# A change to a kernel

A Trainium2 kernel in raw Bass. Each change is traced through the code before it is run; then its result is given, and at the end why.

## The inputs

The reference program's inputs, by name, type and shape:

~~~text
x: float32 [32, 56, 256]
ctx_2048: float32 [32, 1500, 256]
mask_BxS2_ik0: int32 [32, 1500]
g_xattn: float32 [1]
g_ffn: float32 [1]
L0_xattn_Wq: float32 [256, 256]
L0_xattn_bq: float32 [256]
L0_xattn_Wk: float32 [256, 256]
L0_xattn_bk: float32 [256]
L0_xattn_Wv: float32 [256, 256]
L0_xattn_bv: float32 [256]
L0_xattn_Wo: float32 [256, 256]
L0_xattn_bo: float32 [256]
L0_xattn_ln_gamma: float32 [256]
L0_xattn_ln_beta: float32 [256]
L0_xattn_residual_scale: float32 []
L0_ffn_w_router: float32 [256, 8]
L0_ffn_w_fc: float32 [8, 256, 256]
L0_ffn_w_proj: float32 [8, 256, 256]
~~~

## The kernel

This version passes the check below. Parts that the changes do not touch are left out, as marked.

~~~python
import concourse.bass as bass
from concourse import mybir
from contextlib import ExitStack
B, S, D, T = 32, 56, 256, 1500
NH, HD = 16, 16
P = 128
KD = D // P
TC = 125
GC = 4
TG = TC * GC
NG = T // TG
NC = NG * GC
TOK = B * S
NT = TOK // P
NP = B // 2
PW = 2 * S
PG = 2 * NG
PC = 2 * NC
RT = 12
ST = 4
HS = NH // ST
HW = HS * HD
NE = 8
FT = 256
NF = TOK // FT
VW = HD + 1
PB = 4
UN = PC // 2
NW = 2 * NE
NB = 4
CST = (P, P, NE, HS, KD, KD)
EPS = 1e-5
EXP_HI = 5.184705528587072e21
EXP_LO = 1.9287498479639178e-22
BIG = 3.0e38
FAR = 1.0e30
SCALE = HD ** -0.5
RES_SCALE_MAX = 0.3
def gated_cross_attention_moe(nc, a, x1_dram, out):
    fp32, fp32r, i32 = mybir.dt.float32, mybir.dt.float32r, mybir.dt.int32
    ALU = mybir.AluOpType
    ACT = mybir.ActivationFunctionType
    AX = mybir.AxisListType
    with ExitStack() as ctx:
        def sem(name):
            return ctx.enter_context(nc.semaphore(name))
        def sb(name, shape, dt=fp32, scope=ctx):
            return scope.enter_context(nc.sbuf_tensor(name, shape, dt))
        def plain(ap):
            return ap.bitcast(fp32)
        def wait(eng, s, value):
            if not isinstance(value, int) or value > 0:
                eng.wait_ge(s, value)
        def step(f, e):
            return f * NE + e if isinstance(f, int) else None
        yT_hi = sb("yT_hi", [P, KD, TOK], fp32r)
        yT_lo = sb("yT_lo", [P, KD, TOK], fp32r)
# ... lines 58 to 86 left out
        att = ExitStack()
        wk_hi = sb("wk_hi", [P, KD, D], fp32r, scope=att)
        wk_lo = sb("wk_lo", [P, KD, D], fp32r, scope=att)
        wv_hi = sb("wv_hi", [P, KD, D], fp32r, scope=att)
        wv_lo = sb("wv_lo", [P, KD, D], fp32r, scope=att)
        wq = sb("wq", [P, KD, D], scope=att)
        m_bias = sb("m_bias", [P, B * NC], scope=att)
        xnT = sb("xnT", [P, KD, PW], scope=att)
        qT = sb("qT", [P, KD, PW], scope=att)
        raw = sb("raw", [P, 2, KD, TG], scope=att)
        c_hi = sb("c_hi", [P, 2, KD, TG], fp32r, scope=att)
        c_lo = sb("c_lo", [P, 2, KD, TG], fp32r, scope=att)
        kh = sb("kh", [P, 2, KD, TG], fp32r, scope=att)
        kl = sb("kl", [P, 2, KD, TG], fp32r, scope=att)
        vst = sb("vst", [P, 2, GC, NH, VW], scope=att)
        q_rnd = sb("q_rnd", [P, KD, S], fp32r, scope=att)
# ... lines 103 to 130 left out
        sc_ps = ctx.enter_context(nc.psum_tensor("sc_ps", [P, 4, 512], fp32))
        k_ps = ctx.enter_context(nc.psum_tensor("k_ps", [P, KD, 512], fp32))
        v_ps = ctx.enter_context(nc.psum_tensor("v_ps", [P, 512], fp32))
        o_ps = ctx.enter_context(nc.psum_tensor("o_ps", [P, 512], fp32))
        side_ps = k_ps[:, 0, :]
        logit_ps = [k_ps[:, 1, :], o_ps[:, :]]
        first_side = sc_ps[:, 0, :]
        first_v = [v_ps[:, :], sc_ps[:, 3, :]]
        cst_in = sem("cst_in")
        row_in = sem("row_in")
        mask_in = sem("mask_in")
        wk_in = sem("wk_in")
        wq_in = sem("wq_in")
        wv_in = sem("wv_in")
        wo_in = sem("wo_in")
        ones_done = sem("ones_done")
        o_clear = sem("o_clear")
        whi_done = sem("whi_done")
        wlo_done = sem("wlo_done")
        m_ready = sem("m_ready")
        tanh_done = sem("tanh_done")
        scale_done = sem("scale_done")
        wr_split = sem("wr_split")
        raw_in = [sem(f"raw_in{i}") for i in range(2)]
        ctx_hi = sem("ctx_hi")
        ctx_split = sem("ctx_split")
        kproj_done = sem("kproj_done")
        vproj_done = sem("vproj_done")
        k_hi = sem("k_hi")
        k_lo = sem("k_lo")
        v_evac = sem("v_evac")
        q_step = sem("q_step")
        q_ready = sem("q_ready")
        scores_done = sem("scores_done")
        exp_done = sem("exp_done")
        clip_done = sem("clip_done")
        pv_done = sem("pv_done")
        o_evac = sem("o_evac")
        sum_split = sem("sum_split")
        sel_done = sem("sel_done")
        xq_in = sem("xq_in")
        xn_done = sem("xn_done")
        xt_done = sem("xt_done")
        xT_done = sem("xT_done")
        qp_done = sem("qp_done")
        qT_done = sem("qT_done")
        xr_in = sem("xr_in")
        xb_done = sem("xb_done")
        sum_done = sem("sum_done")
        sum_evac = sem("sum_evac")
# ... lines 181 to 212 left out
        def bcast(ap, n):
            return ap.partition_broadcast(n)
        @block.sync
        def _(sp):
            sp.dma_start(raw[:, 0, :, :], a["ctxT"][0]).then_inc(raw_in[0], 16)
            sp.dma_start(cst[:, :], a["cst"]).then_inc(cst_in, 16)
            sp.dma_start(wv[:, :, :], a["wv"]).then_inc(wv_in, 16)
            sp.dma_start(mask_i[0:TC, :], a["mask"]).then_inc(mask_in, 16)
            sp.dma_start(raw[:, 1, :, :], a["ctxT"][1]).then_inc(raw_in[1], 16)
            sp.dma_start(wr[:, :, :], a["wr"]).then_inc(wr_split, 16)
            sp.dma_start(wo[:, :, :], a["wo"]).then_inc(wo_in, 16)
            def load_group(n, s):
                wait(sp, ctx_split, KD * (n - 1))
                sp.dma_start(raw[:, s, :, :], a["ctxT"][bass.ds(n, 1)].squeeze(0)).then_inc(raw_in[s], 16)
            def pack(i):
                sp.wait_ge(norm_done, i + 1)
                for q in range(ST):
                    sp.dma_start(rec[q * 32 + HD:q * 32 + 2 * HD, 0:ST:2, :],
                                 rec[q * 32:q * 32 + HD, 1:ST:2, :]).then_inc(packed, 16)
            for n in range(2, PG):
                load_group(n, n % 2)
            for q in range(PG):
                load_group(PG + q, q % 2)
            with sp.Fori(2, NP) as i:
                for q in range(PG):
                    load_group(i * PG + q, q % 2)
                    if q == 0:
                        pack(i - 2)
            pack(NP - 2)
            sp.wait_ge(pv_done, B * NC)
            for part, (t0, t1, pairs) in enumerate(((0, 2, NP - 1), (2, RT, NP - 1), (RT, NT, NP))):
                sp.wait_ge(x1_out, 16 * pairs)
                sp.dma_start(acc[:, t0:t1, :], x1_dram[t0 * P:t1 * P, :].rearrange("(t p) d -> p t d", p=P))\
                    .then_inc(acc_in[part], 16)
                if part == 0:
                    pack(NP - 1)
            for f in range(NF):
# ... lines 250 to 253 left out
        def _(pool):
# ... lines 255 to 257 left out
            def inv_std(ln, i):
                pool.wait_ge(var_done[ln], i + 1)
                pool.tensor_tensor(rstd[ln][0:PW, :], var_e[ln][0:PW, :], mhalf[0:PW, :], ALU.pow)\
                    .then_inc(rstd_done[ln], 1)
            def x_plus_beta(i):
                pool.wait_ge(xr_in, 16 * i + 16)
                pool.tensor_tensor(xr[0:PW, :], xr[0:PW, :], bet[0:PW, :], ALU.add).then_inc(xb_done, 1)
            def expert_lo(i):
                pool.wait_ge(wehi_done, i + 1)
                pool.tensor_tensor(we_lo[:, bass.ds(i, 1), :, :].squeeze(1), w_raw[:, :, :],
                                   plain(we_hi[:, bass.ds(i, 1), :, :].squeeze(1)), ALU.subtract).then_inc(welo_done, 1)
            def pair(i, first=False, final=False):
                expert_lo(i)
                if not final:
                    inv_std(0, i + 1)
                if not first:
                    x_plus_beta(i - 1)
                    inv_std(1, i - 1)
                    inv_std(2, i - 1)
            inv_std(0, 0)
            pool.wait_ge(scale_done, 4)
            pair(0, first=True)
            with pool.Fori(1, NP - 1) as i:
                pair(i)
            pair(NP - 1, final=True)
            def h_low(f):
                for e in range(NE):
                    u = f * NE + e
                    at = step(f, e)
                    pool.wait_ge(hhi_done, u + 1)
                    pool.tensor_tensor(h_lo[:, e % NB, :, :], h_sq[:, e % 2, :, :], plain(h_hi[:, e % NB, :, :]),
                                       ALU.subtract).then_inc(hlo_done, 1)
                    if at == 5:
                        x_plus_beta(NP - 1)
                        inv_std(1, NP - 1)
                    if at == 6:
                        inv_std(2, NP - 1)
# ... lines 295 to 298 left out
        def _(pe):
            def mm3(ps, w_h, w_l, m_h, m_l, first, last):
                pe.matmul(ps, w_h, m_h, start=first, stop=False)
                pe.matmul(ps, w_h, m_l, start=False, stop=False)
                return pe.matmul(ps, w_l, m_h, start=False, stop=last)
            def k_proj(n, m, s, side=None):
                if m == 0:
                    pe.wait_ge(ctx_split, KD * (n + 1))
                if side:
                    wait(pe, *side)
                wait(pe, k_lo, KD * (n - 1) + m + 1)
                ws = slice(m * P, (m + 1) * P)
                for k in range(KD):
                    last = mm3(k_ps[:, m, 0:TG], wk_hi[:, k, ws], wk_lo[:, k, ws], c_hi[:, s, k, :], c_lo[:, s, k, :],
                               k == 0, k == KD - 1)
                last.then_inc(kproj_done, 1)
            def v_proj(n, half, s):
                v_bank = first_v[half] if isinstance(n, int) and n == 0 else v_ps
                if v_bank is v_ps:
                    wait(pe, v_evac, 2 * n + half)
                for j in range(2):
                    cs = slice((2 * half + j) * TC, (2 * half + j + 1) * TC)
                    for k in range(KD):
                        last = mm3(v_bank[0:TC, j * D:(j + 1) * D], c_hi[:, s, k, cs], c_lo[:, s, k, cs],
                                   wv_hi[:, k, :], wv_lo[:, k, :], k == 0, k == KD - 1)
                last.then_inc(vproj_done, 1)
            def scores(i, c):
                n = i * PC + c
                b, g = c // NC, c // GC
                if c % NC == 0:
                    pe.wait_ge(q_ready, 4 * i + 2 * b + 2)
                if c % GC == 0:
                    pe.wait_ge(k_lo, KD * (i * PG + g + 1))
                wait(pe, exp_done, n - 1)
                cs = slice(c % GC * TC, (c % GC + 1) * TC)
                for m in range(KD):
                    for term, (k, q) in enumerate(((kh, q_hi), (kh, q_lo), (kl, q_hi))):
                        for r in range(2):
                            rows = slice(r * HW, (r + 1) * HW)
                            last = pe.matmul(sc_ps[0:TC, 2 * (c % 2) + r, m * HS * S:(m + 1) * HS * S],
                                             k[rows, g % 2, m, cs], q[rows, b, m, :, :], start=term == 0, stop=term == 2)
                last.then_inc(scores_done, 1)
            def pv(i, c):
                n = i * PC + c
                if c % NC == 0:
                    wait(pe, o_evac, 2 * i + c // NC)
                if c % 2 == 0:
                    pe.wait_ge(v_evac, i * UN + c // 2 + 1)
                    pe.wait_ge(clip_done, n + 2)
                for h in range(NH):
                    col, q = divmod(h, ST)
                    at = (h // HS % 2 * KD + h // (2 * HS)) * HS + h % HS
                    last = pe.matmul(o_ps[q * 32:q * 32 + VW, col * S:(col + 1) * S], vst[0:TC, c // GC % 2, c % GC, h, :],
                                     prob[0:TC, c % PB, at * S:(at + 1) * S], start=(c % NC == 0 and col == 0),
                                     stop=(c % NC == NC - 1), skip_group_check=True)
                last.then_inc(pv_done, 1)
            def x_transpose(i, bank=side_ps):
                pe.wait_ge(xn_done, i + 1)
                for k in range(KD):
                    last = pe.transpose(bank[:, k * PW:(k + 1) * PW], xn[0:PW, k * P:(k + 1) * P], ident[0:PW, 0:PW])
                last.then_inc(xt_done, 1)
            def q_proj(i, bank=side_ps):
                pe.wait_ge(xT_done, i + 1)
                for m in range(KD):
                    for k in range(KD):
                        last = pe.matmul(bank[:, m * PW:(m + 1) * PW], wq[:, k, m * P:(m + 1) * P], xnT[:, k, :],
                                         start=(k == 0), stop=(k == KD - 1))
                last.then_inc(qp_done, 1)
            def spread_sums(i):
                pe.wait_ge(sum_split, 4 * i + 4)
                pe.matmul(side_ps[:, 0:ST * PW], sumsel_r[:, :], sum_hi[:, :, :], start=True, stop=False)
                pe.matmul(side_ps[:, 0:ST * PW], sumsel_r[:, :], sum_lo[:, :, :], start=False, stop=True).then_inc(sum_done, 1)
            def out_proj(i):
                pe.wait_ge(packed, 16 * ST * (i + 1))
                for k in range(KD):
                    last = pe.matmul(side_ps[0:PW, 0:D], rec[:, 2 * k, :], wo[:, k, :], start=(k == 0), stop=(k == KD - 1))
                last.then_inc(op_done, 1)
            def y_transpose(i):
                pe.wait_ge(y_done, i + 1)
                for k in range(KD):
                    last = pe.transpose(side_ps[:, k * PW:(k + 1) * PW], dlt[0:PW, k * P:(k + 1) * P], ident[0:PW, 0:PW])
                last.then_inc(yt_done, 1)
            def router(part, t):
                ts = slice(t * P, (t + 1) * P)
                both = logit_ps[part][:, t * 2 * NE:(t + 1) * 2 * NE]
                pe.matmul(both, yT_hi[:, 0, ts], wr_2[:, 0, :, :], start=True, stop=False, skip_group_check=True)
                for k in range(KD):
                    pe.matmul(both[:, 0:NE], yT_lo[:, k, ts], wr_2[:, k, 0, :], start=False, stop=False, skip_group_check=True)
                pe.matmul(both, yT_hi[:, 1, ts], wr_2[:, 1, :, :], start=False, stop=True, skip_group_check=True)\
                    .then_inc(lg_done, 1)
            def pair(i, first=False, final=False):
                freed = {}
                if not first:
                    freed.update({0: (ylo_done, i), 2: (sum_evac, i), 8: (dlt_evac, i)})
                if not final:
                    freed.update({4: (xT_done, i + 2), 6: (qT_done, i + 2)})
                for u in range(UN):
                    q, half = divmod(u, 2)
                    n = i * PG + q + 1
                    more = not (final and q == PG - 1)
                    scores(i, 2 * u)
                    if first and u == 0:
                        pe.wait_ge(v_evac, 2)
                    scores(i, 2 * u + 1)
                    if more:
                        k_proj(n, half, (q + 1) % 2, freed.get(u))
                        v_proj(n, half, (q + 1) % 2)
                        if half == 1:
                            pe.wait_ge(k_lo, KD * n + 1)
                    if u == 1 and not first:
                        spread_sums(i - 1)
                    if u == 3 and not final:
                        x_transpose(i + 1)
                    if u == 5 and not final:
                        q_proj(i + 1)
                    if u == 7 and not first:
                        out_proj(i - 1)
                    if u == 10 and final:
                        pe.wait_ge(ylo_done, NP - 1)
                        pe.wait_ge(wr_split, 18)
                        pe.wait_ge(k_lo, KD * B * NG)
                        for t in range(RT):
                            router(0, t)
                    if u == 11 and not first:
                        y_transpose(i - 1)
                    if first and u == 1:
                        pe.wait_ge(o_clear, 1)
                    if not (first and u == 0):
                        for d in (2, 1):
                            pv(*((i, 2 * u - d) if u > 0 else (i - 1, PC - d)))
            pe.wait_ge(cst_in, 16)
            x_transpose(0, first_side)
            pe.wait_ge(wq_in, 16)
            q_proj(0, first_side)
            pe.wait_ge(wlo_done, 1)
            k_proj(0, 0, 0)
            k_proj(0, 1, 0)
            pe.wait_ge(wlo_done, 2)
            for half in range(2):
                v_proj(0, half, 0)
            pair(0, first=True)
            pe.wait_ge(wo_in, 16)
            pe.wait_ge(sel_done, 1)
            for i in range(1, NP - 1):
                pair(i)
            pair(NP - 1, final=True)
            def fc(f, e):
                u = f * NE + e
                wait(pe, relu_done, u - 1)
                for m in range(KD):
                    ws = slice(m * P, (m + 1) * P)
                    for k in range(KD):
                        last = mm3(sc_ps[:, e % 2, m * FT:(m + 1) * FT], we_hi[:, 2 * e, k, ws], we_lo[:, 2 * e, k, ws],
                                   yT_hi[:, k, bass.ds(f * FT, FT)], yT_lo[:, k, bass.ds(f * FT, FT)], k == 0, k == KD - 1)
                last.then_inc(fc_done, 1)
            def proj(f, e):
                u = f * NE + e
                pe.wait_ge(hlo_done, u + 1)
                wait(pe, acc_done, 2 * u - 2)
                for t in range(2):
                    ts = slice(t * P, (t + 1) * P)
                    for k in range(KD):
                        last = mm3(sc_ps[:, 2 + e % 2, t * D:(t + 1) * D], h_hi[:, e % NB, k, ts], h_lo[:, e % NB, k, ts],
                                   we_hi[:, 2 * e + 1, k, :], we_lo[:, 2 * e + 1, k, :], k == 0, k == KD - 1)
                last.then_inc(y2_done, 1)
            def experts(f, first=False):
                for e in range(NE):
# ... lines 466 to 477 left out
                    if at == 9:
                        y_transpose(NP - 1)
                    if at == 12:
                        pe.wait_ge(ylo_done, NP + 1)
                        for t in range(RT, NT):
                            router(1, t)
            pe.wait_ge(welo_done, NW)
            pe.wait_ge(exp_done, B * NC - 1)
            fc(0, 0)
            for d in (2, 1):
                pv(NP - 1, PC - d)
            experts(0, first=True)
            experts(1)
            with pe.Fori(2, NF) as f:
                experts(f)
            proj(NF - 1, NE - 2)
            proj(NF - 1, NE - 1)
        @block.scalar
        def _(act):
            def k_hi_evac(n, m, s):
                act.wait_ge(kproj_done, KD * n + m + 1)
                if m == 0:
                    wait(act, scores_done, GC * (n - 1))
                act.activation(kh[:, s, m, :], k_ps[:, m, 0:TG], ACT.Identity, bias=bk[:, m:m + 1]).then_inc(k_hi, 1)
            def ctx_high(n, s, count):
                act.wait_ge(raw_in[s], 16 * count)
                wait(act, vproj_done, 2 * (n - 1))
                act.activation(c_hi[:, s, :, :], raw[:, s, :, :], ACT.Copy).then_inc(ctx_hi, 1)
            def exps(i, c):
                n = i * PC + c
                act.wait_ge(scores_done, n + 1)
                wait(act, pv_done, n - PB + 1)
                act.activation(prob[0:TC, c % PB, :].rearrange("p (c n) -> p c n", c=2),
                               sc_ps[0:TC, 2 * (c % 2):2 * (c % 2) + 2, 0:NH * S // 2], ACT.Exp,
                               scale=SCALE, bias=m_bias[0:TC, bass.ds(n, 1)]).then_inc(exp_done, 1)
            def x_transposed(i, bank=side_ps):
                act.wait_ge(xt_done, i + 1)
                wait(act, qp_done, i)
                act.activation(xnT[:, :, :], bank[:, 0:KD * PW].rearrange("p (k n) -> p k n", k=KD),
                               ACT.Copy).then_inc(xT_done, 1)
            def sums_spread(i):
                act.wait_ge(sum_done, i + 1)
                wait(act, op_done, i)
                act.activation(rec[:, :, :], side_ps[:, 0:ST * PW].rearrange("p (c n) -> p c n", c=ST),
                               ACT.Copy).then_inc(sum_evac, 1)
            def y_transposed(i):
                act.wait_ge(yt_done, i + 1)
                act.activation(yT_hi[:, :, bass.ds(i * PW, PW)], side_ps[:, 0:KD * PW].rearrange("p (k n) -> p k n", k=KD),
                               ACT.Copy).then_inc(yhi_done, 1)
            def load_matrix(i):
                wait(act, welo_done, i)
                act.dma_start(w_raw[:, :, :], a["we"][bass.ds(i, 1)].squeeze(0)).then_inc(wraw_in, 16)
            def expert_hi(i):
                act.wait_ge(wraw_in, 16 * i + 16)
                act.activation(we_hi[:, bass.ds(i, 1), :, :].squeeze(1), w_raw[:, :, :], ACT.Copy).then_inc(wehi_done, 1)
            def load_xq(i):
                wait(act, xn_done, i)
                act.dma_start(xq[0:PW, :], a["x"][bass.ds(i * PW, PW), :]).then_inc(xq_in, 16)
            def load_xr(i):
                wait(act, x1_done, i)
                act.dma_start(xr[0:PW, :], a["x"][bass.ds(i * PW, PW), :]).then_inc(xr_in, 16)
            def store_x1(i):
                act.wait_ge(x1_done, i + 1)
                act.dma_start(x1_dram[bass.ds(i * PW, PW), :], x1[0:PW, :]).then_inc(x1_out, 16)
            def second_of_two(part):
                cols = slice(0, RT) if part == 0 else slice(RT, NT)
                act.wait_ge(diff_done, part + 1)
                act.activation(e21[:, cols], e21[:, cols], ACT.Exp).then_inc(e21_done, 1)
            def pair(i, first=False, final=False):
                for u in range(UN):
                    q, half = divmod(u, 2)
                    if u == 0 and not final:
                        load_xq(i + 1)
                    if u == 10:
                        if not first:
                            store_x1(i - 1)
                        load_xr(i)
                        if not final:
                            load_matrix(i + 1)
                    if half == 0 and not (final and q >= PG - 2):
                        ctx_high(i * PG + q + 2, q % 2, i * NG + q // 2 + 2)
                    exps(i, 2 * u)
                    exps(i, 2 * u + 1)
                    if not (final and q == PG - 1):
                        k_hi_evac(i * PG + q + 1, half, (q + 1) % 2)
                    if u == 1:
                        if not first:
                            sums_spread(i - 1)
                        expert_hi(i)
                    if u == 3 and not final:
                        x_transposed(i + 1)
                    if u == 11 and not first:
                        y_transposed(i - 1)
                    if u == 11 and final:
                        second_of_two(0)
            act.dma_start(xq[0:PW, :], a["x"][0:PW, :]).then_inc(xq_in, 16)
            act.dma_start(wk[:, :, :], a["wk"]).then_inc(wk_in, 16)
            act.dma_start(wq[:, :, :], a["wq"]).then_inc(wq_in, 16)
            act.dma_start(rowv[:, :], bcast(a["rows"], P)).then_inc(row_in, 16)
            ctx_high(0, 0, 1)
            x_transposed(0, first_side)
            for src, dst, arrived in ((wk, wk_hi, wk_in), (wv, wv_hi, wv_in)):
                act.wait_ge(arrived, 16)
                act.activation(dst[:, :, :], src[:, :, :], ACT.Copy).then_inc(whi_done, 1)
            ctx_high(1, 1, 1)
            act.wait_ge(row_in, 16)
            act.activation(tg[:, :], gates[:, 0:2], ACT.Tanh).then_inc(tanh_done, 1)
            load_matrix(0)
            act.wait_ge(cst_in, 16)
            for m in range(KD):
                k_hi_evac(0, m, 0)
            act.wait_ge(m_ready, 1)
            pair(0, first=True)
            with act.Fori(1, NP - 1) as i:
                pair(i)
            pair(NP - 1, final=True)
            def hidden(f, first=False):
                for e in range(NE):
# ... lines 596 to 606 left out
                    if at == 0:
                        sums_spread(NP - 1)
                    if at == 7:
                        store_x1(NP - 1)
                    if at == 9:
                        y_transposed(NP - 1)
                    if at == 15:
                        second_of_two(1)
            hidden(0, first=True)
            hidden(1)
            with act.Fori(2, NF) as f:
# ... lines 618 to 620 left out
        def _(dve):
            seq = [0]
            def then(ins):
                seq[0] += 1
                ins.then_inc(dve_seq, 1)
                dve.wait_ge(dve_seq, seq[0])
            def statistics(ln, i, src):
                dve.bn_stats(st6[ln][0:PW, :], src[0:PW, :]).then_inc(ln_step[ln], 1)
                dve.wait_ge(ln_step[ln], 2 * i + 1)
                dve.memset(held[ln][:, :], 0.0)
                dve.bn_aggr(mv[ln][0:PW, :], st6[ln][0:PW, :]).then_inc(ln_step[ln], 1)
                dve.wait_ge(ln_step[ln], 2 * i + 2)
                dve.tensor_scalar(var_e[ln][0:PW, :], mv[ln][0:PW, 1:2], EPS, None, ALU.add).then_inc(var_done[ln], 1)
            def normalised(ln, i, dst, src):
                dve.wait_ge(rstd_done[ln], i + 1)
                return dve.tensor_scalar(dst[0:PW, :], src[0:PW, :], mv[ln][0:PW, 0:1], rstd[ln][0:PW, :],
                                         ALU.subtract, ALU.mult)
            def k_lo_evac(n, m, s):
                dve.wait_ge(k_hi, KD * n + m + 1)
                dve.scalar_tensor_tensor(kl[:, s, m, :], k_ps[:, m, 0:TG], bk[:, m:m + 1], plain(kh[:, s, m, :]),
                                         ALU.add, ALU.subtract).then_inc(k_lo, 1)
            def ctx_low(n, k, s):
                dve.wait_ge(ctx_hi, n + 1)
                dve.tensor_tensor(c_lo[:, s, k, :], raw[:, s, k, :], plain(c_hi[:, s, k, :]), ALU.subtract)\
                    .then_inc(ctx_split, 1)
            def v_evac_step(n, half, s):
                v_bank = first_v[half] if isinstance(n, int) and n == 0 else v_ps
                dve.wait_ge(vproj_done, 2 * n + half + 1)
                wait(dve, pv_done, (n - 2) * GC + 2 * half + 2)
                shape = [TC, 2, NH, HD]
                dve.tensor_tensor(vst[0:TC, s, 2 * half:2 * half + 2, :, 0:HD],
                                  v_bank[0:TC, :].rearrange("p (j h d) -> p j h d", j=2, h=NH),
                                  bv[0:TC, :].rearrange("p (h d) -> p h d", h=NH).unsqueeze(1).to_broadcast(shape),
                                  ALU.add).then_inc(v_evac, 1)
            def q_evac(i, bank=side_ps):
                dve.wait_ge(qp_done, i + 1)
                wait(dve, q_step, 4 * i)
                dve.tensor_tensor(qT[:, :, :], bank[:, 0:KD * PW].rearrange("p (m n) -> p m n", m=KD),
                                  bq[:, :].unsqueeze(2).to_broadcast([P, KD, PW]), ALU.add).then_inc(qT_done, 1)
            def q_split(i, b):
                n = 2 * i + b
                src = qT[:, :, b * S:(b + 1) * S]
                dve.wait_ge(qT_done, i + 1)
                wait(dve, q_ready, 2 * n)
                dve.tensor_copy(q_rnd[:, :, :], src).then_inc(q_step, 1)
                dve.wait_ge(q_step, 2 * n + 1)
                dve.tensor_tensor(q_rem[:, :, :], src, plain(q_rnd[:, :, :]), ALU.subtract).then_inc(q_step, 1)
            def q_high(i, b):
                n = 2 * i + b
                dve.wait_ge(q_step, 2 * n + 2)
                wait(dve, scores_done, NC * (n - 1))
                q_diagonal(q_hi, b, plain(q_rnd[:, :, :]))
            def q_low(i, b):
                dve.wait_ge(q_step, 2 * (2 * i + b) + 2)
                q_diagonal(q_lo, b, q_rem[:, :, :])
            def q_diagonal(dst, b, part):
                shape = [P, KD, HS, S]
                dve.tensor_tensor(dst[:, b, :, :, :], part.unsqueeze(2).to_broadcast(shape),
                                  hmask[:, :].unsqueeze(1).unsqueeze(3).to_broadcast(shape), ALU.mult).then_inc(q_ready, 1)
            def o_evac_step(i, b):
                dve.wait_ge(pv_done, NC * (2 * i + b + 1))
                if b == 0:
                    wait(dve, norm_done, i)
                dve.tensor_copy(ctxo[:, :, b * S:(b + 1) * S],
                                o_ps[:, 0:ST * S].rearrange("p (c n) -> p c n", c=ST)).then_inc(o_evac, 1)
            def sums_split(i, b):
                n, cols = 2 * i + b, slice(b * S, (b + 1) * S)
                dve.wait_ge(o_evac, n + 1)
                wait(dve, sum_done, i)
                dve.tensor_copy(sum_hi[:, :, cols], ctxo[:, :, cols]).then_inc(sum_split, 1)
                dve.wait_ge(sum_split, 2 * n + 1)
                dve.tensor_tensor(sum_lo[:, :, cols], ctxo[:, :, cols], plain(sum_hi[:, :, cols]),
                                  ALU.subtract).then_inc(sum_split, 1)
            def inverse(i, col):
                dve.wait_ge(sum_evac, i + 1)
                dve.reciprocal(rec[:, col, :], rec[:, col, :]).then_inc(rec_done, 1)
            def divide(i):
                dve.wait_ge(rec_done, ST * (i + 1))
                dve.tensor_tensor(rec[:, :, :], ctxo[:, :, :], rec[:, :, :], ALU.mult).then_inc(norm_done, 1)
            def delta(i):
                dve.wait_ge(op_done, i + 1)
                dve.scalar_tensor_tensor(dlt[0:PW, :], side_ps[0:PW, 0:D], rs[0:PW, 0:1], bo[0:PW, :],
                                         ALU.mult, ALU.add).then_inc(dlt_evac, 1)
            def delta_statistics(i):
                dve.wait_ge(dlt_evac, i + 1)
                statistics(1, i, dlt)
            def x_after(i):
                normalised(1, i, dlt, dlt).then_inc(x1_step, 1)
                dve.wait_ge(x1_step, 2 * i + 1)
                dve.tensor_tensor(dlt[0:PW, :], dlt[0:PW, :], gam[0:PW, :], ALU.mult).then_inc(x1_step, 1)
                dve.wait_ge(x1_step, 2 * i + 2)
                dve.wait_ge(xb_done, i + 1)
                wait(dve, x1_out, 16 * i)
                dve.tensor_tensor(x1[0:PW, :], dlt[0:PW, :], xr[0:PW, :], ALU.add).then_inc(x1_done, 1)
            def x_after_statistics(i):
                dve.wait_ge(x1_done, i + 1)
                statistics(2, i, x1)
            def y_low(i):
                dve.wait_ge(yhi_done, i + 1)
                dve.tensor_tensor(yT_lo[:, :, bass.ds(i * PW, PW)], side_ps[:, 0:KD * PW].rearrange("p (k n) -> p k n", k=KD),
                                  plain(yT_hi[:, :, bass.ds(i * PW, PW)]), ALU.subtract).then_inc(ylo_done, 1)
            def route_parts(part):
                t0, t1 = (0, RT) if part == 0 else (RT, NT)
                shape = [P, t1 - t0, NE]
                revs = rev_e[:, :].unsqueeze(1).to_broadcast(shape)
                return t0, t1, revs, (lambda b: b[:, t0:t1].unsqueeze(2).to_broadcast(shape))
            def route_largest(part, top, pick):
                t0, t1, revs, over_e = route_parts(part)
                lg, ht = logit[:, t0:t1, :], hit[:, t0:t1, :]
                if top is top1:
                    dve.wait_ge(lg_done, t1)
                    both = logit_ps[part][:, t0 * 2 * NE:t1 * 2 * NE].rearrange("p (t r e) -> p t r e", r=2, e=NE)
                    then(dve.tensor_copy(lg, both[:, :, 0, :]))
                    then(dve.tensor_tensor(lg, lg, both[:, :, 1, :], ALU.add))
                else:
                    then(dve.scalar_tensor_tensor(lg, pick1[:, t0:t1, :], -BIG, lg, ALU.mult, ALU.add))
                then(dve.tensor_reduce(top[:, t0:t1], lg, AX.X, ALU.max))
# ... lines 738 to 741 left out
                if top is top2:
                    dve.tensor_tensor(e21[:, t0:t1], top2[:, t0:t1], top1[:, t0:t1], ALU.subtract).then_inc(diff_done, 1)
            def route_weights(part):
                t0, t1, _, over_e = route_parts(part)
                p1, p2 = pick1[:, t0:t1, :], pick2[:, t0:t1, :]
                dve.wait_ge(e21_done, part + 1)
                then(dve.tensor_scalar(pr2[:, t0:t1], e21[:, t0:t1], 1.0, None, ALU.add))
                then(dve.reciprocal(pr1[:, t0:t1], pr2[:, t0:t1]))
                then(dve.tensor_scalar(pr1[:, t0:t1], pr1[:, t0:t1], tg[:, 1:2], None, ALU.mult))
                then(dve.tensor_tensor(pr2[:, t0:t1], pr1[:, t0:t1], e21[:, t0:t1], ALU.mult))
                dve.tensor_tensor(p1, p1, over_e(pr1), ALU.mult)
                then(dve.tensor_tensor(p2, p2, over_e(pr2), ALU.mult))
                then(dve.tensor_tensor(w_tok[:, t0:t1, :], p1, p2, ALU.add))
            def clip(i, c):
                dve.wait_ge(exp_done, i * PC + c + 1)
                p = prob[0:TC, c % PB, :]
                dve.tensor_scalar(p, p, EXP_LO, EXP_HI, ALU.max, ALU.min).then_inc(clip_done, 1)
            def pair(i, first=False, final=False):
                for u in range(UN):
                    q, half = divmod(u, 2)
                    before_clips(i, u, first, final)
                    if not (final and q >= PG - 2):
                        ctx_low(i * PG + q + 2, half, q % 2)
                    clip(i, 2 * u)
                    clip(i, 2 * u + 1)
                    if not (final and q == PG - 1):
                        k_lo_evac(i * PG + q + 1, half, (q + 1) % 2)
                        v_evac_step(i * PG + q + 1, half, (q + 1) % 2)
                if not first:
                    y_low(i - 1)
            def before_clips(i, u, first, final):
                if u == 0:
                    q_split(i, 1)
                if u == 1:
                    if not first:
                        o_evac_step(i - 1, 1)
                        sums_split(i - 1, 1)
                    q_high(i, 1)
                if u == 2:
                    if not final:
                        dve.wait_ge(xq_in, 16 * (i + 2))
                        statistics(0, i + 1, xq)
                    q_low(i, 1)
                    if not first:
                        inverse(i - 1, 0)
                if u == 3:
                    if not final:
                        normalised(0, i + 1, xn, xq).then_inc(xn_done, 1)
                    if not first:
                        inverse(i - 1, 1)
                if u == 4 and not first:
                    inverse(i - 1, 2)
                    inverse(i - 1, 3)
                if u == 5 and not first:
                    divide(i - 1)
                if u == 6 and not final:
                    q_evac(i + 1)
                    q_split(i + 1, 0)
                if u == 7:
                    o_evac_step(i, 0)
                    sums_split(i, 0)
                    if not final:
                        q_high(i + 1, 0)
                if u == 8:
                    if not first:
                        delta(i - 1)
                        delta_statistics(i - 1)
                    if not final:
                        q_low(i + 1, 0)
                if u == 9 and not first:
                    x_after(i - 1)
                    x_after_statistics(i - 1)
                if u == 10 and not first:
                    normalised(2, i - 1, dlt, x1).then_inc(y_done, 1)
                if final and u == 11:
                    route_largest(0, top1, pick1)
                    route_largest(0, top2, pick2)
            dve.wait_ge(xq_in, 16)
            statistics(0, 0, xq)
            normalised(0, 0, xn, xq).then_inc(xn_done, 1)
            ctx_low(0, 0, 0)
            ctx_low(0, 1, 0)
            for i, (src, hi, lo) in enumerate(((wk, wk_hi, wk_lo), (wv, wv_hi, wv_lo))):
                dve.wait_ge(whi_done, i + 1)
                dve.tensor_tensor(lo[:, :, :], src[:, :, :], plain(hi[:, :, :]), ALU.subtract).then_inc(wlo_done, 1)
            dve.wait_ge(cst_in, 16)
            q_evac(0, first_side)
            q_split(0, 0)
            q_high(0, 0)
            q_low(0, 0)
            dve.wait_ge(mask_in, 16)
            dve.tensor_scalar(m_bias[0:TC, :], mask_i[0:TC, :], 0.5, -FAR, ALU.is_le, ALU.mult).then_inc(m_ready, 1)
            dve.wait_ge(row_in, 16)
            dve.wait_ge(ones_done, 2)
            dve.tensor_copy(sumsel_r[:, :], sumsel[:, :]).then_inc(sel_done, 1)
            for m in range(KD):
                k_lo_evac(0, m, 0)
            for half in range(2):
                v_evac_step(0, half, 0)
            dve.memset(o_ps[:, :], 0.0).then_inc(o_clear, 1)
            dve.memset(held[0][:, :], 0.0).then_inc(ylo_done, 1)
# ... lines 843 to 847 left out
            for t, by in ((bo, rs[:, 0:1]), (gam, tg[:, 0:1]), (bet, tg[:, 0:1])):
                dve.tensor_scalar(t[:, :], t[:, :], by, None, ALU.mult).then_inc(scale_done, 1)
            dve.wait_ge(wr_split, 16)
            dve.tensor_copy(wr_2[:, :, 0, :], wr[:, :, :]).then_inc(wr_split, 1)
            dve.wait_ge(wr_split, 17)
            dve.tensor_tensor(wr_2[:, :, 1, :], wr[:, :, :], plain(wr_2[:, :, 0, :]), ALU.subtract).then_inc(wr_split, 1)
            dve.wait_ge(scale_done, 4)
            pair(0, first=True)
            with dve.Fori(1, NP - 1) as i:
                pair(i)
            pair(NP - 1, final=True)
            def accumulate(f, e):
                u = f * NE + e
                dve.wait_ge(y2_done, u + 1)
                for t in range(2):
                    tile = f * 2 + t
                    if e > 0:
                        dve.wait_ge(acc_done, 2 * u - 1 + t)
                    total = acc[:, bass.ds(tile, 1), :].squeeze(1)
                    dve.scalar_tensor_tensor(total, sc_ps[:, 2 + e % 2, t * D:(t + 1) * D],
                                             w_tok[:, bass.ds(tile, 1), e], total, ALU.mult, ALU.add).then_inc(acc_done, 1)
# ... lines 869 to 881 left out
            def beside_experts(at):
# ... lines 883 to 893 left out
                if at == 5:
                    delta(NP - 1)
                    delta_statistics(NP - 1)
                if at == 6:
# ... lines 898 to 902 left out
                if at == 10:
                    y_low(NP - 1)
                if at == 13:
                    route_largest(1, top1, pick1)
# ... lines 907 to 917 left out
def kernel(x, ctx_2048, mask_BxS2_ik0, g_xattn, g_ffn, L0_xattn_Wq, L0_xattn_bq, L0_xattn_Wk, L0_xattn_bk,
# ... lines 919 to 923 left out
    def rows(w):
        w = np.asarray(w)
        w = w.reshape(w.shape[:-2] + (KD, P, w.shape[-1]))
        return np.ascontiguousarray(np.moveaxis(w, -3, -2))
    def row(v):
        return np.ascontiguousarray(np.asarray(v).reshape(1, -1))
# ... lines 930 to 932 left out
    arrays = {
# ... lines 934 to 941 left out
        "cst": np.ascontiguousarray(np.concatenate([
            np.eye(P, dtype=np.float32),
            (r[:, None] == r[None, :] // 32 * 32 + HD).astype(np.float32),
            np.tile(NE - np.arange(NE, dtype=np.float32), (P, 1)),
# ... lines 946 to 949 left out
    args = {k: nc.dram_tensor(f"in_{k}", v.shape, mybir.dt.from_np(v.dtype), kind="ExternalInput").ap()
            for k, v in arrays.items()}
    out = nc.dram_tensor("out_y", (P, NT, D), mybir.dt.float32, kind="ExternalOutput").ap()
    x1_dram = nc.dram_tensor("x1_scratch", (TOK, D), mybir.dt.float32, kind="Internal").ap()
# ... lines 954 to 958 left out
~~~

## The check

Each version is built for the chip and then run in the instruction-level simulator with its race detector on. The run must end, and the outputs must be finite and agree with the reference within bounds. A version can fail by a data race, a semaphore race, a deadlock, NaN or inf, wrong values, a read of memory that it has not written, or a refusal by the build. The simulator fills memory that was never written with NaN and refuses most reads of bytes that still belong to an earlier tile.

## Change 1, to the kernel above

~~~diff
--- before.py
+++ after.py
@@ -156,6 +156,8 @@
         ctx_split = sem("ctx_split")
         kproj_done = sem("kproj_done")
         vproj_done = sem("vproj_done")
+        kpart_done = sem("kpart_done")
+        vpart_done = sem("vpart_done")
         k_hi = sem("k_hi")
         k_lo = sem("k_lo")
         v_evac = sem("v_evac")
@@ -322,6 +324,42 @@
                         last = mm3(v_bank[0:TC, j * D:(j + 1) * D], c_hi[:, s, k, cs], c_lo[:, s, k, cs],
                                    wv_hi[:, k, :], wv_lo[:, k, :], k == 0, k == KD - 1)
                 last.then_inc(vproj_done, 1)
+            def kv_terms(s, k):
+                return ((wk_hi, c_hi[:, s, k, :]), (wk_hi, c_lo[:, s, k, :]), (wk_lo, c_hi[:, s, k, :])), \
+                       ((c_hi[:, s, k, :], wv_hi), (c_hi[:, s, k, :], wv_lo), (c_lo[:, s, k, :], wv_hi))
+            def kv_part(n, half, s, part, side=None):
+                if part == 0:
+                    if half == 0:
+                        pe.wait_ge(ctx_split, KD * (n + 1))
+                    if side:
+                        wait(pe, *side)
+                    wait(pe, k_lo, KD * (n - 1) + half + 1)
+                    wait(pe, v_evac, 2 * n + half)
+                else:
+                    pe.wait_ge(kpart_done, 2 * (n - 1) + half + 1)
+                    pe.wait_ge(vpart_done, 2 * (n - 1) + half + 1)
+                k_rows = slice(part * HW, (part + 1) * HW)
+                v_rows = slice((1 - part) * HW, (2 - part) * HW)
+                ws = slice(half * P, (half + 1) * P)
+                for k in range(KD):
+                    k_terms, v_terms = kv_terms(s, k)
+                    for t in range(3):
+                        begin, end = part == 0 and k == 0 and t == 0, part == 1 and k == KD - 1 and t == 2
+                        w, c_m = k_terms[t]
+                        c_s, w_m = v_terms[t]
+                        for j in range(2):
+                            cs = slice((2 * half + j) * TC, (2 * half + j + 1) * TC)
+                            v_last = pe.matmul(v_ps[0:TC, j * D:(j + 1) * D], c_s[v_rows, cs], w_m[v_rows, k, :],
+                                               start=begin and j == 0, stop=end, skip_group_check=True)
+                            if j == 0:
+                                k_last = pe.matmul(k_ps[:, half, 0:TG], w[k_rows, k, ws], c_m[k_rows, :],
+                                                   start=begin, stop=end)
+                if part == 0:
+                    k_last.then_inc(kpart_done, 1)
+                    v_last.then_inc(vpart_done, 1)
+                else:
+                    k_last.then_inc(kproj_done, 1)
+                    v_last.then_inc(vproj_done, 1)
             def scores(i, c):
                 n = i * PC + c
                 b, g = c // NC, c // GC
@@ -396,13 +434,8 @@
                     q, half = divmod(u, 2)
                     n = i * PG + q + 1
                     more = not (final and q == PG - 1)
-                    scores(i, 2 * u)
-                    if first and u == 0:
-                        pe.wait_ge(v_evac, 2)
-                    scores(i, 2 * u + 1)
                     if more:
-                        k_proj(n, half, (q + 1) % 2, freed.get(u))
-                        v_proj(n, half, (q + 1) % 2)
+                        kv_part(n, half, (q + 1) % 2, 0, freed.get(u))
                         if half == 1:
                             pe.wait_ge(k_lo, KD * n + 1)
                     if u == 1 and not first:
@@ -413,14 +446,20 @@
                         q_proj(i + 1)
                     if u == 7 and not first:
                         out_proj(i - 1)
+                    if u == 11 and not first:
+                        y_transpose(i - 1)
+                    scores(i, 2 * u)
+                    if more:
+                        kv_part(n, half, (q + 1) % 2, 1)
+                    if first and u == 0:
+                        pe.wait_ge(v_evac, 2)
+                    scores(i, 2 * u + 1)
                     if u == 10 and final:
                         pe.wait_ge(ylo_done, NP - 1)
                         pe.wait_ge(wr_split, 18)
                         pe.wait_ge(k_lo, KD * B * NG)
                         for t in range(RT):
                             router(0, t)
-                    if u == 11 and not first:
-                        y_transpose(i - 1)
                     if first and u == 1:
                         pe.wait_ge(o_clear, 1)
                     if not (first and u == 0):
@@ -501,6 +540,7 @@
                 act.activation(kh[:, s, m, :], k_ps[:, m, 0:TG], ACT.Identity, bias=bk[:, m:m + 1]).then_inc(k_hi, 1)
             def ctx_high(n, s, count):
                 act.wait_ge(raw_in[s], 16 * count)
+                wait(act, kproj_done, KD * (n - 1))
                 wait(act, vproj_done, 2 * (n - 1))
                 act.activation(c_hi[:, s, :, :], raw[:, s, :, :], ACT.Copy).then_inc(ctx_hi, 1)
             def exps(i, c):
@@ -557,17 +597,17 @@
                     if half == 0 and not (final and q >= PG - 2):
                         ctx_high(i * PG + q + 2, q % 2, i * NG + q // 2 + 2)
                     exps(i, 2 * u)
-                    exps(i, 2 * u + 1)
-                    if not (final and q == PG - 1):
-                        k_hi_evac(i * PG + q + 1, half, (q + 1) % 2)
-                    if u == 1:
-                        if not first:
-                            sums_spread(i - 1)
-                        expert_hi(i)
+                    if u == 1 and not first:
+                        sums_spread(i - 1)
                     if u == 3 and not final:
                         x_transposed(i + 1)
                     if u == 11 and not first:
                         y_transposed(i - 1)
+                    if not (final and q == PG - 1):
+                        k_hi_evac(i * PG + q + 1, half, (q + 1) % 2)
+                    exps(i, 2 * u + 1)
+                    if u == 1:
+                        expert_hi(i)
                     if u == 11 and final:
                         second_of_two(0)
             act.dma_start(xq[0:PW, :], a["x"][0:PW, :]).then_inc(xq_in, 16)
@@ -763,12 +803,12 @@
                     if not (final and q >= PG - 2):
                         ctx_low(i * PG + q + 2, half, q % 2)
                     clip(i, 2 * u)
+                    if u == 11 and not first:
+                        y_low(i - 1)
+                    if not (final and q == PG - 1):
+                        v_evac_step(i * PG + q + 1, half, (q + 1) % 2)
+                        k_lo_evac(i * PG + q + 1, half, (q + 1) % 2)
                     clip(i, 2 * u + 1)
-                    if not (final and q == PG - 1):
-                        k_lo_evac(i * PG + q + 1, half, (q + 1) % 2)
-                        v_evac_step(i * PG + q + 1, half, (q + 1) % 2)
-                if not first:
-                    y_low(i - 1)
             def before_clips(i, u, first, final):
                 if u == 0:
                     q_split(i, 1)
@@ -794,9 +834,12 @@
                     inverse(i - 1, 3)
                 if u == 5 and not first:
                     divide(i - 1)
+                if u == 5 and not final:
+                    q_evac(i + 1)
                 if u == 6 and not final:
-                    q_evac(i + 1)
                     q_split(i + 1, 0)
+                if u == 7 and not first:
+                    delta(i - 1)
                 if u == 7:
                     o_evac_step(i, 0)
                     sums_split(i, 0)
@@ -804,7 +847,6 @@
                         q_high(i + 1, 0)
                 if u == 8:
                     if not first:
-                        delta(i - 1)
                         delta_statistics(i - 1)
                     if not final:
                         q_low(i + 1, 0)
~~~

### Trace

1. The hunks, in order.
- H1: new semaphores `kpart_done`, `vpart_done`.
- H2: `kv_terms`, `kv_part`: the K and V projections split into two parts by contraction rows 0:64 and 64:128 (HW = 4·16 = 64). Writes `k_ps[:, half]` and `v_ps`; reads `wk_*`, `wv_*`, `c_hi`, `c_lo`.
- H3/H4: PE `pair`: part 0, then the side-bank work (`side_ps` = `k_ps[:, 0]`), `scores(2u)`, part 1, `scores(2u+1)`. `y_transpose` moves up.
- H5: `ctx_high` gains a `kproj_done` wait.
- H6: ACT order: `exps(2u)`, side evacuations, `k_hi_evac`, `exps(2u+1)`.
- H7: DVE order: `clip(2u)`, `y_low`, `v_evac_step`, `k_lo_evac`, `clip(2u+1)`.
- H8/H9: `q_evac` moves to u=5, `delta` to u=7.

2. Constants: KD=2, NG=3, NC=12, PG=6, PC=24, UN=12, n = 6i+q+1.

3. Operands and row tiles in `kv_part`. Part 0 uses K rows 0:64 and V rows 64:128; part 1 swaps them. Both operands of each matmul start on the same partition, 0 or 64. `k_ps[:, half]` and `v_ps` are different banks, so the interleaved row tiles target different banks. Do part 0 and part 1 hit one bank from different row tiles at once? Part 1 opens with `pe.wait_ge(kpart_done, 2*(n-1)+half+1)` and the same on `vpart_done`. For n=1, half=0 this is 1; for half=1 it is 2; for n=2, half=0 it is 3. Only `kv_part` increments them, from n=1 on, so the counts match. Part 1 to the next part 0 on `v_ps` is ordered by `wait(pe, v_evac, 2*n+half)`: n=1, half=1 needs 3, the evacuation of (1,0), which waits `vproj_done` ≥ 3.

4. Accumulation flags on `v_ps`. `start=begin and j == 0` is set once per group. The Trainium skill, "PSUM — Partial Sum Buffer", gives this idiom: one first flag clears the bank's bits on the written quadrants, and a later group on disjoint columns overwrites. Columns 0:256 and 256:512 are disjoint and 125 partitions cover four quadrants, so V sums correctly over both parts.

5. Does the side work land inside an open K group? Only half=0 writes bank `k_ps[:, 0]`, at even u. `spread_sums`, `x_transpose`, `q_proj`, `out_proj`, `y_transpose` run at u = 1, 3, 5, 7, 11, where half=1 and the open group is in `k_ps[:, 1]`. Each follows `pe.wait_ge(k_lo, KD*n+1)`, the evacuation of (n,0). The next even u waits `freed`: u=2 `sum_evac`, u=4 `xT_done`, u=6 `qT_done`, u=8 `dlt_evac`, u=0 `ylo_done`. In the final pair at u=11 `more` is false, but u=10 waited `k_lo` ≥ 192, the total (2·96). The side bank is ordered.

6. Start-up cycle, pair 0, u=0. PE: part 0 (n=1) waits `ctx_split` ≥ 4, `k_lo` ≥ 1, `v_evac` ≥ 2. The last two come from the DVE prologue. `ctx_low(1, ·)` is not printed; it can only sit in lines 843 to 847, left out, and the old `k_proj(1,0)` needed the same count. In the old order the DVE's own u=0 only gave `ctx_low(2,0)`, so group 1 precedes `pair`.

7. `ctx_high` in ACT at u=0: n=2, waits `vproj_done` ≥ 2 and `kproj_done` ≥ 2, both from the prologue. At u=2 it waits 4 and 4, from part 1 of u=1. It overwrites `c_hi[:, q%2]` of group n-2, whose readers are covered by those counts.

8. Steady cycle at a unit u.
- PE part 1 then `scores(2u+1)` waits `exp_done` ≥ n_c-1, an earlier unit's exp.
- ACT: `exps(2u)` waits `scores_done` and `pv_done` ≥ 2u-3 (relative), produced at the end of PE unit u-1, which issues pv(2u-4), pv(2u-3), giving 2u-2. Met.
- `sums_spread`, `x_transposed`, `y_transposed` wait on PE work issued before `scores(2u)`.
- `k_hi_evac` waits `kproj_done` from part 1, which needs no ACT work of this unit. Its `scores_done` ≥ 4(n-1) = 4q (m=0, u=2q) is met by chunks up to 4q-1.
- DVE `v_evac_step(n, half)` waits `pv_done` ≥ (n-2)·4+2·half+2 = 4(q-1)+2·half+2 = 2u-2. PE unit u-1 delivers 2u-2, as above. For pair 0, u=1: value 0, skipped; u=2: needs 2, from pv(0), pv(1) at the end of u=1, which wait `clip_done` ≥ 2 from DVE u=0.
No cycle here.

9. Moved DVE items. `q_evac(i+1)` sits in `before_clips` at u=5 and waits `qp_done` ≥ i+2. PE `q_proj` at u=5 follows part 0 of u=5, needing `v_evac` and `k_lo` from DVE u=4, and `xT_done` from ACT u=3. None needs DVE u=5. `ctx_split` at half=1 is not waited. `q_evac` overwrites `qT` after `q_step` ≥ 4(i+1), reached by `q_split(i,1)` at u=0. `divide(i-1)` precedes it without PE need.

10. `delta(i-1)` at DVE u=7 waits `op_done` ≥ i. `out_proj` at PE u=7 needs `packed` ≥ 64i. SP issues `pack(i-1)` in its trip i+1 after `load_group((i+1)·6, 0)`, which waits `ctx_split` ≥ 2(6i+5), groups through 6i+4. `ctx_low` for group 6i+q+2 = 6i+4 is q=2, u=4,5, both ahead of DVE u=7. `norm_done` comes from u=5. For the last, `pack(NP-2)` follows `load_group(95)`, needing group 93 = 90+q+2, q=1. The chain is satisfied. `delta` writes `dlt`, last read by `y_transpose(i-2)`; the DVE's earlier `y_low(i-2)` waited `yhi_done`, which waited `yt_done`. `delta_statistics` keeps its `dlt_evac` wait.

11. `y_transpose(i-1)` at PE u=11 waits `y_done` from DVE u=10, which needs `inv_std(2)` on Pool after `x_after_statistics` at u=9; no PE u=11 work is involved. `y_low` at DVE u=11 waits `yhi_done` from ACT after `exps(22)`. `ylo_done` carries one prologue increment, so after `y_low(i-1)` it is i+1, while `freed[0]` waits only `(ylo_done, i)`. Does PE pair i, u=0 then need `y_low(i-2)`? That is the call made in pair i-1, giving count (i-1)+1 = i. The number is right: pair i-1 runs `y_low(i-2)`.

12. Final pair, u=10/11. The router at PE u=10 waits `k_lo` ≥ 192 (DVE u=9) and writes `k_ps[:, 1]`. It reads `yT` tokens below 12·128 = 1536, pairs 0 to 13 (14·112 = 1568), under `ylo_done` ≥ 15, i.e. `y_low(13)`. DVE `route_largest` at u=11 waits `lg_done`, then `diff_done` feeds `second_of_two(0)` after `exps(23)`. `y_transpose(14)` writes bank 0, the logits sit in bank 1. `experts`, `hidden`, `beside_experts` are partly left out and not judged.

13. First pair, `sc_ps` banks. `scores(0,0)` writes banks 0,1 (`first_side` is bank 0), after `q_ready`, behind `q_evac(0)`. `scores(0,1)` writes bank 3 after `v_evac` ≥ 2. Kept.

14. `kh`/`kl` slot (q+1)%2 is written while `scores` reads slot q%2; `kl` follows `k_hi`, which carries the `scores_done` wait. For half=1 the ACT has already passed that wait at half=0. `expert_hi` only moves later; Pool needs it before `inv_std(0,i+1)` at u=2–3, still met.

15. Weighing. No race, cycle or miscount was found. The riskiest new access is part 1 writing `k_ps[:, half]` and `v_ps` from the other row tile, closed by the `kpart_done`/`vpart_done` waits. The remaining risk is a group check on interleaved or 64-row fp32r matmuls. The forecast is a pass.

Verdict before the run: it passes the check (chance of passing: 70 in 100).

### Result

The version passed the check. It also gave the right result on a Trainium2 chip.

## Why change 1 passed

A near version failed with a data race:

~~~text
PsumBankConflict: PSUM bank conflict (core 0): PE WRITE(v_ps) and the earlier PE WRITE(v_ps) both use PSUM bank 6, partitions 0-31, and nothing orders them: the earlier instruction is PE instruction #60 and engine PE is only synchronized with PE instructions through #42. PSUM collision: two Tensor Engine matmuls from different row tiles (stationary operands at SBUF partitions 64 and 0, tiling mode 64x128) write the same PSUM bank quadrant (partitions 0-124 and 0-124) without ordering. The PE array runs different row tiles of one tiling mode concurrently; on trn2 this is NRT error 1004 (PSUM_COLLISION) at 4 or more fp32 columns per matmul and silently wrong sums at 1-2 columns.
[cut]
~~~

From that version to this one:

~~~diff
--- before.py
+++ after.py
@@ -157,4 +157,6 @@
         kproj_done = sem("kproj_done")
         vproj_done = sem("vproj_done")
+        kpart_done = sem("kpart_done")
+        vpart_done = sem("vpart_done")
         k_hi = sem("k_hi")
         k_lo = sem("k_lo")
@@ -334,4 +336,7 @@
                     wait(pe, k_lo, KD * (n - 1) + half + 1)
                     wait(pe, v_evac, 2 * n + half)
+                else:
+                    pe.wait_ge(kpart_done, 2 * (n - 1) + half + 1)
+                    pe.wait_ge(vpart_done, 2 * (n - 1) + half + 1)
                 k_rows = slice(part * HW, (part + 1) * HW)
                 v_rows = slice((1 - part) * HW, (2 - part) * HW)
@@ -350,5 +355,8 @@
                                 k_last = pe.matmul(k_ps[:, half, 0:TG], w[k_rows, k, ws], c_m[k_rows, :],
                                                    start=begin, stop=end)
-                if part == 1:
+                if part == 0:
+                    k_last.then_inc(kpart_done, 1)
+                    v_last.then_inc(vpart_done, 1)
+                else:
                     k_last.then_inc(kproj_done, 1)
                     v_last.then_inc(vproj_done, 1)
~~~

The riskiest place is the split in `kv_part`. Part 0 contracts V over rows 64:128 and K over rows 0:64. Part 1 swaps them and accumulates into the same banks, `v_ps` and `k_ps[:, half]`. Each bank is therefore written from two row tiles.

The deciding rule comes from the Trainium skill, "PSUM — Partial Sum Buffer": different row tiles may not access one bank at the same time, and software must synchronise them. The message agrees.

The guard is `pe.wait_ge(vpart_done, 2 * (n - 1) + half + 1)` and its `kpart_done` twin, met by increments on part 0's last V and K matmuls: 1 for (n=1, half=0), 2 for (1,1), 3 for (2,0).

The near version lacks these waits and increments. Its message names two PE writes to `v_ps`, bank 6, with stationary operands at partitions 64 and 0. The prologue issues 42 matmuls and transposes and part 0 of (1, 0) issues 18, so #60 is the last V matmul of that part 0. The next write to `v_ps` is in part 1 of the same group, with only queue order and `scores(i, 2 * u)` between them. `k_ps` has the same exposure; no message shows it (not run). The original `v_proj` used all 128 rows per matmul, so the case did not arise.

On `v_ps`, part 1 to the next part 0 is ordered by `wait(pe, v_evac, 2 * n + half)`. The chip run also gave the right result.

The trace in hindsight. The forecast was right. Step 3 decided it: it asked whether both parts hit one bank from different row tiles and closed on the `kpart_done`/`vpart_done` waits, counts 1, 2, 3, which recount correctly. One remark in step 14 is false, without effect on the verdict: `expert_hi` does not move later, since the same instructions of unit 1 precede it on ACT in both versions. Step 6 rested on left-out lines for `ctx_low(1, ·)`, inferring its place from the old `k_proj` wait; the pass confirms that the count arrives. Step 12 left `experts`, `hidden` and `beside_experts` unjudged. The pass settles the doubt in step 15: the check accepts the interleaved 64-row fp32r matmuls.

To carry over. When a contraction is split into partition halves that accumulate into one PSUM bank, check that each change of row tile on that bank follows an explicit drain or waits, directly or through another engine's wait, on a semaphore incremented by the last matmul of the earlier tile or a later matmul. TensorE queue order alone does not keep them apart.
